# A change to a kernel

A Trainium2 kernel in Tile. Each change is traced through the code before it is run; then its result is given, and at the end why.

## The inputs

The reference program's inputs, by name, type and shape:

~~~text
x: float32 [8, 256, 320]
ctx_2048: float32 [8, 256, 512]
fside_S_0: float32 [256]
L0_xattn_Wq: float32 [320, 320]
L0_xattn_Wk: float32 [320, 512]
L0_xattn_Wv: float32 [320, 512]
L0_xattn_Wk_ip: float32 [320, 512]
L0_xattn_Wv_ip: float32 [320, 512]
L0_xattn_Wo: float32 [320, 320]
L0_xattn_bo: float32 [320]
L1_xattn_W_q: float32 [320, 320]
L1_xattn_W_k: float32 [512, 320]
L1_xattn_W_v: float32 [512, 320]
L1_xattn_W_k_ip: float32 [512, 320]
L1_xattn_W_v_ip: float32 [512, 320]
L1_xattn_W_out: float32 [320, 320]
L1_xattn_b_out: float32 [320]
~~~

## The kernel

This version passes the check below.

~~~python
from contextlib import ExitStack
import concourse.bass as bass
import concourse.tile as tile
from concourse import mybir
from concourse.masks import make_identity
from concourse._compat import with_exitstack
F32 = mybir.dt.float32
AF = mybir.ActivationFunctionType
ALU = mybir.AluOpType
AX = mybir.AxisListType
P = 128
B, S, C = 8, 256, 320
T, E = 256, 512
H, D = 20, 16
NE = E // P
CH = (0, 128, 192)
NC = len(CH)
QUADS = [(m, [8 * m + 2 * j + i for j in range(4)], i) for m in range(2) for i in range(2)]
QUADS += [(2, [16, 18, 17, 19], 2)]
NQ = len(QUADS)
NH = S // P
NPAIR = H // 2
HP = P // 2
QP = P // 4
TXT0 = 77
TXT1 = 252
NIP = T - TXT1
TC1 = TXT1 // 2
SCALE = 0.25
SEM_SCALE = 0.5
EPS2 = 1e-24
WV = D + NIP
W1 = WV + TC1
W2 = WV + TXT1
SHIFT = NQ + 1
@with_exitstack
def kernel_body(
    ctx: ExitStack,
    tc: tile.TileContext,
    x: bass.AP,
    xT: bass.AP,
    enc: bass.AP,
    encT: bass.AP,
    mask: bass.AP,
    WqT: bass.AP,
    WkT: bass.AP,
    WvT: bass.AP,
    WkipT: bass.AP,
    WvipT: bass.AP,
    WoT: bass.AP,
    bo: bass.AP,
    Wq1: bass.AP,
    Wk1: bass.AP,
    Wv1: bass.AP,
    Wkip1: bass.AP,
    Wvip1: bass.AP,
    Wo1: bass.AP,
    bo1: bass.AP,
    out: bass.AP,
):
    nc = tc.nc
    ET = mybir.EngineType
    ctx.enter_context(
        tc.manual_schedule(engines={ET.PE, ET.DVE, ET.Activation, ET.Pool})
    )
    const = ctx.enter_context(tc.tile_pool(name="const", bufs=1))
    io = ctx.enter_context(tc.tile_pool(name="io", bufs=2))
    bp = ctx.enter_context(tc.tile_pool(name="bp", bufs=2))
    work = ctx.enter_context(tc.tile_pool(name="work", bufs=3))
    small = ctx.enter_context(tc.tile_pool(name="small", bufs=2))
    PS = bass.MemoryType.PSUM
    ps_sc = ctx.enter_context(tc.tile_pool(name="ps_sc", bufs=1, space=PS))
    ps_mm = ctx.enter_context(tc.tile_pool(name="ps_mm", bufs=2, space=PS))
    ps_y = ctx.enter_context(tc.tile_pool(name="ps_y", bufs=2, space=PS))
    def mm_tile(name):
        return ps_mm.tile([P, 512], F32, tag="mm", name=name)
    def bc(ap, shape):
        return ap.to_broadcast(shape)
    def twice(*ts):
        for t in ts:
            nc.gpsimd.tensor_copy(t[:, :, C:], t[:, :, C - HP : C])
    def new_c(name, again=0):
        t = const.tile([P, NC, C + again], F32, tag=name, name=name)
        nc.gpsimd.memset(t[0:64, 2, :], 0.0)
        return t
    def new_e(name, pool=const, tag=None, again=0):
        return pool.tile([P, NE, C + again], F32, tag=tag or name, name=name)
    def load_c(t, w, eng):
        eng.dma_start(out=t[:, 0:2, 0:C], in_=w[0:256, :].rearrange("(m p) c -> p m c", p=P))
        eng.dma_start(out=t[64:128, 2, 0:C], in_=w[256:320, :])
    def load_e(t, w, eng):
        n = min(C, t.shape[2])
        eng.dma_start(out=t[:, :, 0:n], in_=w[:, 0:n].rearrange("(k p) c -> p k c", p=P))
    def load_part(t, at, w, c0, c1, eng):
        eng.dma_start(
            out=t[:, :, at : at + c1 - c0], in_=w[:, c0:c1].rearrange("(k p) c -> p k c", p=P)
        )
    def load_xT(b, eng):
        t = io.tile([P, NC, S], F32, tag="xT", name=f"xT_{b}", bufs=1)
        eng.dma_start(out=t[:, 0:2, :], in_=xT[b, 0:256, :].rearrange("(m p) s -> p m s", p=P))
        eng.dma_start(out=t[:, 2, :], in_=xT[b, CH[2] :, :])
        bat[b]["xT"] = t
    def load_encT(b, eng):
        t = io.tile([P, NE, T], F32, tag="encT", name=f"encT_{b}")
        eng.dma_start(out=t, in_=encT[b].rearrange("(k p) t -> p k t", p=P))
        bat[b]["encT"] = t
    def load_resid(b):
        r = bat[b]
        r["x"] = io.tile([P, NH, C], F32, tag="x", name=f"x_{b}", bufs=1)
        nc.sync.dma_start(out=r["x"], in_=x[b].rearrange("(n p) c -> p n c", p=P))
        for half in range(NH):
            nc.gpsimd.tensor_tensor(r["x"][:, half, :], r["x"][:, half, :], bo_b, ALU.add)
    bat = [{} for _ in range(B)]
    load_xT(0, nc.sync)
    load_encT(0, nc.sync)
    wq, wq1 = new_c("wq", HP), new_c("wq1", HP)
    wo, wo1 = new_c("wo"), new_c("wo1")
    wk, wkip = [
        [const.tile([P, NE, n], F32, tag=f"{name}{n}", name=f"{name}{n}") for n in (P, C + HP - P)]
        for name in ("wk", "wkip")
    ]
    wk1 = const.tile([P, NE, C - HP], F32, tag="wk1", name="wk1")
    wv, wvip, wv1 = new_e("wv"), new_e("wvip"), new_e("wv1", again=NIP)
    wkip1, wvip1 = new_e("wkip1", bp, "gv0", HP), new_e("wvip1", bp, "gv1")
    bo_b = const.tile([P, C], F32, tag="bo_b", name="bo_b")
    bo1_b = const.tile([P, C], F32, tag="bo1_b", name="bo1_b")
    load_c(wq, WqT, nc.scalar)
    load_part(wk[0], 0, WkT, 0, P, nc.scalar)
    load_part(wkip[0], 0, WkipT, 0, P, nc.scalar)
    load_e(wv, WvT, nc.sync)
    load_e(wvip, WvipT, nc.sync)
    for w, given in ((wk, WkT), (wkip, WkipT)):
        load_part(w[1], 0, given, P, C, nc.sync)
        load_part(w[1], C - P, Wk1, C - HP, C, nc.sync)
    zeros = work.tile([P, S], F32, tag="qz", name="zeros", bufs=2)
    nc.vector.memset(zeros, 0.0)
    ps = mm_tile("zeros")
    for i in range(4):
        nc.tensor.matmul(ps[:, :S], zeros[:, :P], zeros, start=True, stop=True)
    one = small.tile([P, 1], F32, tag="one", name="one", bufs=1)
    nc.vector.memset(one, 0.0)
    nc.scalar.activation(one, one, AF.Exp)
    ident = const.tile([P, P], F32, tag="ident", name="ident")
    make_identity(nc, ident)
    def band(t, parts, n, step):
        nc.gpsimd.memset(t, 1.0)
        nc.gpsimd.affine_select(
            out=t, in_=t, compare_op=ALU.is_ge, fill=0.0, base=0,
            pattern=[[-step, n]], channel_multiplier=1,
        )
        nc.gpsimd.affine_select(
            out=t, in_=t, compare_op=ALU.is_ge, fill=0.0, base=step - 1,
            pattern=[[step, n]], channel_multiplier=-1,
        )
    head_m = const.tile([P, 8], F32, tag="head_m", name="head_m")
    band(head_m, P, 8, D)
    quad_m = const.tile([P, 3], F32, tag="quad_m", name="quad_m")
    nc.vector.tensor_reduce(
        quad_m[:, 0:2], head_m.rearrange("p (j i) -> p i j", i=2), AX.X, ALU.add
    )
    nc.vector.tensor_tensor(quad_m[:, 2:3], head_m[:, 0:1], head_m[:, 2:3], ALU.add)
    for j in (5, 7):
        nc.vector.tensor_tensor(quad_m[:, 2:3], quad_m[:, 2:3], head_m[:, j : j + 1], ALU.add)
    tok_m = const.tile([P, 2], F32, tag="tok_m", name="tok_m")
    nc.gpsimd.memset(tok_m, 1.0)
    nc.gpsimd.affine_select(
        out=tok_m[:, 0:1], in_=tok_m[:, 0:1], compare_op=ALU.is_ge, fill=0.0,
        base=TXT0 - 1, pattern=[[0, 1]], channel_multiplier=-1,
    )
    nc.gpsimd.affine_select(
        out=tok_m[:, 1:2], in_=tok_m[:, 1:2], compare_op=ALU.is_ge, fill=0.0,
        base=-TXT0, pattern=[[0, 1]], channel_multiplier=1,
    )
    hn_m = const.tile([H * NIP, H], F32, tag="hn_m", name="hn_m")
    band(hn_m, H * NIP, H, NIP)
    def columns(w, k, m):
        if isinstance(w, list):
            w, m = (w[0], 0) if m == 0 else (w[1], m - 1)
        return w[:, k, m * P : (m + 1) * P]
    twice(wq)
    NB = B * NIP
    ipnT = const.tile([P, NE, NB], F32, tag="ipnT", name="ipnT")
    kipA = const.tile([P, NC, NB], F32, tag="kipA", name="kipA")
    vipA = const.tile([NB, C], F32, tag="vipA", name="vipA")
    ip = {}
    def ip_squares(_):
        ip["n"] = work.tile([NB, E], F32, tag="et1", name="ip_n", bufs=2)
        ip["rn"] = small.tile([NB, 1], F32, tag="ip_rn", name="ip_rn", bufs=1)
        nc.vector.tensor_tensor_reduce(
            ip["n"], ip_sb, ip_sb, op0=ALU.mult, op1=ALU.add,
            scale=1.0, scalar=0.0, accum_out=ip["rn"],
        )
        nc.vector.tensor_scalar_max(ip["rn"], ip["rn"], EPS2)
    def ip_norm(_):
        nc.scalar.activation(ip["rn"], ip["rn"], AF.Sqrt)
        nc.vector.reciprocal(ip["rn"], ip["rn"])
        nc.vector.tensor_scalar_mul(ip["n"], ip_sb, ip["rn"])
    def ip_T(_):
        ip["T"] = work.tile([P, NE, NB], F32, tag="aT", name="ipT", bufs=2)
        ps = mm_tile("ps_ipT")
        for i, src in enumerate((ip_sb, ip["n"])):
            for k in range(NE):
                nc.tensor.transpose(
                    ps[:, (i * NE + k) * NB : (i * NE + k + 1) * NB],
                    src[:, k * P : (k + 1) * P],
                    ident[:NB, :NB],
                )
        for i, dst in enumerate((ip["T"], ipnT)):
            nc.vector.tensor_copy(
                dst.rearrange("p k n -> p (k n)"), ps[:, i * NE * NB : (i + 1) * NE * NB]
            )
    def ip_k(m):
        ps = mm_tile(f"ps_kip_{m}")
        for k in range(NE):
            nc.tensor.matmul(
                ps[:, :NB],
                columns(wkip1, k, m),
                ip["T"][:, k, :],
                start=(k == 0),
                stop=(k == NE - 1),
            )
        nc.vector.tensor_copy(kipA[:, m, :], ps[:, :NB])
    def ip_v(_):
        ps = mm_tile("ps_vip")
        project_rows(ps[:NB, :C], lambda k: ip["T"][:, k, :], wvip1)
        nc.vector.tensor_copy(vipA, ps[:NB, :C])
    def project_q(dst, src, w, ms, name):
        ps = mm_tile(f"{name}_{ms[0]}")
        for n, m in enumerate(ms):
            for i in range(NC):
                nc.tensor.matmul(
                    ps[:, n * S : (n + 1) * S],
                    columns(w, i, m),
                    src[:, i, :],
                    start=(i == 0),
                    stop=(i == NC - 1),
                )
        nc.scalar.mul(
            dst[:, ms[0] : ms[-1] + 1, :].rearrange("p m s -> p (m s)"),
            ps[:, : len(ms) * S],
            SCALE,
        )
    def project_k(parts, m, name):
        ps = mm_tile(f"{name}_{m}")
        for w, t0, t1, rhs in parts:
            for k in range(NE):
                nc.tensor.matmul(
                    ps[:, t0:t1],
                    columns(w, k, m),
                    rhs(k),
                    start=(k == 0),
                    stop=(k == NE - 1),
                )
        return ps
    def project_rows(ps, lhsT, w):
        for k in range(NE):
            nc.tensor.matmul(ps, lhsT(k), w[:, k, :], start=(k == 0), stop=(k == NE - 1))
    def transposed(src, dst, name):
        ps = mm_tile(f"{name}_ps")
        for m, c0 in enumerate(CH):
            nc.tensor.transpose(ps[:, m * P : (m + 1) * P], src[:, c0 : c0 + P], ident)
        nc.vector.tensor_copy(dst, ps[:, : NC * P].rearrange("p (m s) -> p m s", m=NC))
    def project_out(aT, w, resid, dst, name):
        ps = mm_tile(f"{name}_o")
        for m in range(NC):
            nc.tensor.matmul(
                ps[:, :C], aT[:, m, :], w[:, m, :], start=(m == 0), stop=(m == NC - 1)
            )
        nc.vector.tensor_tensor(dst, ps[:, :C], resid, ALU.add)
    def attn_T(attn, name):
        aT = work.tile([P, NC, P], F32, tag="aT", name=f"{name}_aT", bufs=2)
        transposed(attn, aT, f"{name}_aT")
        return aT
    def masked_q(qT, u, name):
        m, _, i = QUADS[u]
        qz = work.tile([P, S], F32, tag="qz", name=f"{name}_qz", bufs=2)
        nc.gpsimd.tensor_scalar_mul(qz, qT[:, m, :], quad_m[:, i : i + 1])
        return qz
    def scores(qz, kT, u, name):
        sc = [ps_sc.tile([P, NH, T], F32, tag=f"sc{j}", name=f"{name}_{j}") for j in range(4)]
        for half in range(NH):
            for j in range(4):
                rows = slice(j * QP, (j + 1) * QP)
                nc.tensor.matmul(
                    sc[j][:, half, :],
                    qz[rows, half * P : (half + 1) * P],
                    kT(j)[rows, :],
                    start=True,
                    stop=True,
                )
        return sc
    def unit(layer, b, g, sc, home):
        name = f"{layer}_{b}_{g}"
        nmx = (P, 2, NH, 2) if layer == 0 else (P, 2, NH)
        def pairs(pool, shape, tag, bufs):
            return [
                pool.tile(list(shape), F32, tag=tag, name=f"{tag}_{name}_{x}", bufs=bufs)
                for x in range(2)
            ]
        return {
            "b": b,
            "g": g,
            "sc": sc,
            "nmx": pairs(small, nmx, f"nmx{layer}", 4),
            "e": pairs(work, (P, 2, NH, T), f"e{home}", 2 + home),
            "et": pairs(work, (P, 2, 2, NH, P), f"et{home}", 2),
        }
    def transposed_probs(u, j, tn, t0, copy=None):
        x, i = divmod(j, 2)
        ps = u["sc"][j][:tn].rearrange("p n t -> p (n t)")
        v = ps.rearrange("p (c n s) -> p c n s", c=2, n=NH)
        for c in range(2):
            for half in range(NH):
                nc.tensor.transpose(
                    v[:, c, half, :],
                    u["e"][x][:, i, half, t0 + c * tn : t0 + (c + 1) * tn],
                    ident,
                )
        copy = copy or (nc.vector.tensor_copy if j < 3 else nc.scalar.copy)
        copy(u["et"][x][:tn, i].rearrange("p c n s -> p (c n s)"), ps)
    q0 = const.tile([P, NC, S], F32, tag="q0", name="q0")
    k0 = const.tile([P, NC, T], F32, tag="k0", name="k0")
    v0 = [const.tile([P, 2, H, 2, D], F32, tag=f"v0_{i}", name=f"v0_{i}") for i in range(2)]
    for t in v0:
        nc.gpsimd.memset(t[:, 1, :, 0, :], 0.0)
    q1 = const.tile([P, NC, S], F32, tag="q1", name="q1")
    W_K1 = T + TC1 + NIP
    k1 = const.tile([P, 2, W_K1], F32, tag="k1", name="k1")
    k1c = [const.tile([P, W_K1], F32, tag=f"k1c_{i}", name=f"k1c_{i}") for i in range(2)]
    def l0_q(b, ms):
        project_q(q0, bat[b]["xT"], wq, ms, f"q0_{b}")
    kt = const.tile([P, NC, TXT0], F32, tag="kt", name="kt")
    def load_texts(b):
        t = io.tile([P, NE, 2, TXT0], F32, tag="texts", name=f"texts_{b}", bufs=1)
        for i in range(2):
            nc.sync.dma_start(
                out=t[:, :, i, :],
                in_=encT[b + 1 - i].rearrange("(k p) t -> p k t", p=P)[:, :, :TXT0],
            )
        bat[b]["texts"] = t
    def l0_k(b, m):
        encT_b = bat[b]["encT"]
        two, kept = b >= 2 and b % 2 == 0, b >= 2 and b % 2 == 1
        ip = lambda k: encT_b[:, k, TXT0:T]
        if two:
            t0 = TXT0
            text = bat[b]["texts"]
            parts = [
                (wk, 0, 2 * TXT0, lambda k: text[:, k, :, :].rearrange("p i t -> p (i t)")),
                (wkip, 2 * TXT0, TXT0 + T, ip),
            ]
        elif kept:
            t0 = -TXT0
            parts = [(wkip, 0, T - TXT0, ip)]
        else:
            t0 = 0
            parts = [(wk, 0, TXT0, lambda k: encT_b[:, k, :TXT0]), (wkip, TXT0, T, ip)]
        ps = project_k(parts, m, f"k0_{b}")
        first = TXT0 if kept else 0
        low, high, kc = slice(0, HP), slice(HP, P), k1c[b % 2]
        if m < 2:
            nc.scalar.copy(k0[:, m, first:T], ps[:, t0 + first : t0 + T])
            if kept:
                nc.gpsimd.tensor_copy(k0[:, m, :TXT0], kt[:, m, :])
        else:
            for rows in (low, high):
                nc.scalar.copy(k0[rows, m, first:T], ps[low, t0 + first : t0 + T])
                if kept:
                    nc.scalar.copy(k0[rows, m, :TXT0], kt[low, m, :])
            for rows in (low, high):
                nc.scalar.copy(kc[rows, NIP + first : T], ps[high, t0 + first : t0 + TXT1])
                if kept:
                    nc.scalar.copy(kc[rows, NIP : NIP + TXT0], kt[high, m, :])
        if two:
            nc.scalar.copy(kt[:, m, :], ps[:, :TXT0])
    def l0_v(b, i):
        ps = mm_tile(f"v0_{b}_{i}")
        cols = slice(0, P) if i < 2 else slice(P, T)
        project_rows(ps[:, :C], lambda k: bat[b]["encT"][:, k, cols], wv if i == 0 else wvip)
        v = ps[:, :C].rearrange("p (h d) -> p h d", d=D)
        if i < 2:
            nc.scalar.mul(v0[b % 2][:, 0, :, i, :], v, tok_m[:, i : i + 1])
        else:
            nc.scalar.copy(v0[b % 2][:, 1, :, 1, :], v)
    SPAN0 = ((0, TXT0), (TXT0, T))
    def l0_begin(b, g):
        u = unit(0, b, g, scores(qz[0], lambda j: k0[:, QUADS[g][0], :], g, f"sc0_{b}_{g}"), 0)
        u["den"] = small.tile([P, NH, 4, 2], F32, tag="den0", name=f"den0_{b}_{g}")
        return u
    def l0_max(u, x):
        for j in range(2):
            for a, (t0, t1) in enumerate(SPAN0):
                nc.vector.tensor_reduce(
                    u["nmx"][x][:, j, :, a],
                    u["sc"][2 * x + j][:, :, t0:t1],
                    AX.X,
                    ALU.max,
                    negate=True,
                )
    def l0_exp(u, x):
        for j in range(2):
            for half in range(NH):
                for a, (t0, t1) in enumerate(SPAN0):
                    nc.scalar.activation(
                        u["e"][x][:, j, half, t0:t1],
                        u["sc"][2 * x + j][:, half, t0:t1],
                        AF.Exp,
                        bias=u["nmx"][x][:, j, half, a : a + 1],
                        accum_out=u["den"][:, half, 2 * x + j, a : a + 1],
                    )
    def l0_transposed(u, j):
        transposed_probs(u, j, P, 0)
    def l0_values(u):
        name = f"{u['b']}_{u['g']}"
        o = ps_y.tile([P, S], F32, tag="y", name=f"oT_{name}")
        heads = QUADS[u["g"]][1]
        for c in range(2):
            for j, h in enumerate(heads):
                nc.tensor.matmul(
                    o[j * QP : (j + 1) * QP, :],
                    v0[u["b"] % 2][:, c, h, :, :].rearrange("p a d -> p (a d)"),
                    u["et"][j // 2][:, j % 2, c, :, :].rearrange("p n s -> p (n s)"),
                    start=(c == 0),
                    stop=(c == 1),
                )
        u["rden"] = small.tile([P, NH, 4, 2], F32, tag="rden0", name=f"rden0_{name}")
        nc.vector.reciprocal(u["rden"], u["den"])
        u["o"] = work.tile([P, S], F32, tag="oT", name=f"oT_sb_{name}", bufs=1)
        nc.scalar.copy(u["o"], o)
    def l0_attn(u):
        r = bat[u["b"]]
        m, _, i = QUADS[u["g"]]
        name = f"{u['b']}_{u['g']}"
        if u["g"] == 0:
            r["attn"] = work.tile([P, NH, C], F32, tag="attn0", name=f"attn0_{name}", bufs=1)
        ps = ps_y.tile([P, S], F32, tag="y", name=f"o0_{name}")
        for half in range(NH):
            nc.tensor.transpose(
                ps[:, half * P : (half + 1) * P], u["o"][:, half * P : (half + 1) * P], ident
            )
        rden = u["rden"]
        o = work.tile([P, NH, 4, 2, D], F32, tag="o0", name=f"o0_sb_{name}", bufs=1)
        nc.vector.tensor_tensor(
            o.rearrange("p n j a d -> p (n j a) d"),
            ps.rearrange("p (x d) -> p x d", d=D),
            bc(rden.rearrange("p n j a -> p (n j a)").unsqueeze(2), [P, NH * 8, D]),
            ALU.mult,
        )
        for half in range(NH):
            at = r["attn"][:, half, m * P : min(m * P + P, C)].rearrange(
                "p (j i d) -> p i j d", i=2, d=D
            )
            nc.gpsimd.tensor_tensor(
                at[:, i] if m < 2 else at,
                o[:, half, :, 0, :] if m < 2 else o[:, half, :, 0, :].rearrange("p (i j) d -> p i j d", i=2),
                o[:, half, :, 1, :] if m < 2 else o[:, half, :, 1, :].rearrange("p (i j) d -> p i j d", i=2),
                ALU.add,
            )
    def l0_attn_T(b, half):
        r = bat[b]
        r["aT", half] = attn_T(r["attn"][:, half, :], f"p0_{b}_{half}")
    def l0_out(b, half):
        r = bat[b]
        if half == 0:
            r["x1"] = bp.tile([P, NH, C], F32, tag="x1", name=f"x1_{b}")
        project_out(
            r["aT", half], wo, r["x"][:, half, :], r["x1"][:, half, :], f"p0_{b}_{half}"
        )
    def l1_kip(b, m, k):
        for c0 in (0, T + TC1):
            nc.gpsimd.tensor_copy(k[:, c0 : c0 + NIP], kipA[:, m, b * NIP : (b + 1) * NIP])
    def l1_k(b, m):
        encT_b = bat[b]["encT"]
        ps = project_k([(wk1, 0, TXT1, lambda k: encT_b[:, k, :TXT1])], m, f"k1_{b}")
        nc.scalar.copy(k1[:, m, NIP:T], ps[:, :TXT1])
        nc.scalar.copy(k1[:, m, T : T + TC1], ps[:, :TC1])
        l1_kip(b, m, k1[:, m, :])
        if m == 0:
            kc = k1c[b % 2]
            nc.gpsimd.tensor_copy(kc[:, T : T + TC1], kc[:, NIP : NIP + TC1])
            l1_kip(b, 2, kc)
    def l1_ip(b):
        nc.gpsimd.tensor_copy(wv1[:, :, C:], ipnT[:, :, b * NIP : (b + 1) * NIP])
    def l1_gram(b, c):
        r = bat[b]
        encT_b = r["encT"]
        if c == 0:
            r["gv"] = [
                bp.tile([TC1, NPAIR, w + 2 * WV], F32, tag=f"gv{i}", name=f"gv{i}_{b}")
                for i, w in enumerate((3 * TC1, TC1))
            ]
        gv = r["gv"][c]
        ps = mm_tile(f"g{c}_{b}")
        n = TXT1 - c * TC1
        for k in range(NE):
            nc.tensor.matmul(
                ps[:TC1, :n],
                encT_b[:, k, c * TC1 : (c + 1) * TC1],
                encT_b[:, k, c * TC1 : TXT1],
                start=(k == 0),
                stop=(k == NE - 1),
            )
        blocks = ((TC1, 2.0), (0, 1.0), (TC1, 2.0)) if c == 0 else ((0, 1.0),)
        for i, (t0, f) in enumerate(blocks):
            nc.scalar.mul(
                gv[:, 0, WV + i * TC1 : WV + (i + 1) * TC1], ps[:TC1, t0 : t0 + TC1], f
            )
        n = len(blocks) * TC1
        nc.gpsimd.tensor_copy(
            gv[:, 1:, WV : WV + n],
            bc(gv[:, 0, WV : WV + n].unsqueeze(1), [TC1, NPAIR - 1, n]),
        )
    def l1_v(b, c):
        r = bat[b]
        encT_b, gv = r["encT"], r["gv"][c]
        ps = mm_tile(f"v1_{b}_{c}")
        project_rows(
            ps[:TC1, : C + NIP], lambda k: encT_b[:, k, c * TC1 : (c + 1) * TC1], wv1
        )
        v = ps[:TC1, :C].rearrange("p (g a d) -> p g a d", a=2, d=D)
        for a, c0 in enumerate((0, gv.shape[2] - WV)):
            nc.scalar.copy(gv[:, :, c0 : c0 + D], v[:, :, a, :])
            nc.scalar.copy(
                gv[:, :, c0 + D : c0 + WV],
                bc(ps[:TC1, C : C + NIP].unsqueeze(1), [TC1, NPAIR, NIP]),
            )
    def l1_image(b):
        r = bat[b]
        rows = work.tile([H * NIP, C], F32, tag="attn1", name=f"vip_rows_{b}", bufs=3)
        for n in range(NIP):
            nc.sync.dma_start(
                out=rows[n : H * NIP : NIP, :],
                in_=bc(vipA[b * NIP + n : b * NIP + n + 1, :].unsqueeze(1), [1, H, C]),
            )
        r["vip"] = bp.tile([H * NIP, H, D], F32, tag="vip", name=f"vip_{b}", bufs=1)
        nc.gpsimd.tensor_tensor(
            r["vip"],
            rows.rearrange("p (h d) -> p h d", d=D),
            bc(hn_m.unsqueeze(2), [H * NIP, H, D]),
            ALU.mult,
        )
    def l1_xT(b):
        r = bat[b]
        r["x1T"] = io.tile([P, NC, S], F32, tag="xT", name=f"x1T_{b}", bufs=1)
        for half in range(NH):
            cols = slice(half * P, (half + 1) * P)
            transposed(r["x1"][:, half, :], r["x1T"][:, :, cols], f"x1T_{b}_{half}")
        for half in range(NH):
            nc.gpsimd.tensor_tensor(r["x1"][:, half, :], r["x1"][:, half, :], bo1_b, ALU.add)
    def l1_q(b, ms):
        project_q(q1, bat[b]["x1T"], wq1, ms, f"q1_{b}")
    def is_odd(u):
        return [QUADS[u][1][2 * x] % 2 for x in range(2)]
    def l1_begin(b, g, home):
        r = bat[b]
        if g == 0:
            r["den1"] = small.tile([P, NH, H], F32, tag="den1", name=f"den1_{b}")
            r["n2"] = small.tile([P, NH, H], F32, tag="n2", name=f"n2_{b}")
            r["num1"] = bp.tile([P, NH, H, WV], F32, tag="num1", name=f"num1_{b}")
            r["aip"] = bp.tile([P, NH, H, NIP], F32, tag="aip", name=f"aip_{b}")
        odd = is_odd(g)
        m = QUADS[g][0]
        k = k1[:, m, :] if m < 2 else k1c[b % 2]
        keys = (k[:, W_K1 - T :], k[:, :T])
        u = unit(1, b, g, scores(qz[1], lambda j: keys[odd[j // 2]], g, f"sc1_{b}_{g}"), home)
        u["t0"] = [NIP * o for o in odd]
        return u
    def l1_image_scores(u, x, j, copy):
        h, sc = QUADS[u["g"]][1][2 * x + j], u["sc"][2 * x + j]
        ip = 0 if u["t0"][x] else TXT1
        copy(bat[u["b"]]["aip"][:, :, h, :], sc[:, :, ip : ip + NIP])
    def l1_max(u, x, image=True, heads=range(2)):
        t0 = u["t0"][x]
        for j in heads:
            nc.vector.tensor_reduce(
                u["nmx"][x][:, j, :],
                u["sc"][2 * x + j][:, :, t0 : t0 + TXT1],
                AX.X,
                ALU.max,
                negate=True,
            )
            if image:
                l1_image_scores(u, x, j, nc.vector.tensor_copy)
    def l1_exp(u, x, heads=range(2)):
        t0 = u["t0"][x]
        for j in heads:
            h = QUADS[u["g"]][1][2 * x + j]
            for half in range(NH):
                nc.scalar.activation(
                    u["e"][x][:, j, half, t0 : t0 + TXT1],
                    u["sc"][2 * x + j][:, half, t0 : t0 + TXT1],
                    AF.Exp,
                    bias=u["nmx"][x][:, j, half : half + 1],
                    accum_out=bat[u["b"]]["den1"][:, half, h : h + 1],
                )
    def l1_transposed(u, j, copy=None):
        transposed_probs(u, j, TC1, u["t0"][j // 2], copy)
    def l1_values(u, j, halves=range(NH), copy=nc.vector.tensor_copy):
        r = bat[u["b"]]
        h = QUADS[u["g"]][1][j]
        g, odd = divmod(h, 2)
        et, gv, t0 = u["et"][j // 2][:TC1, j % 2], r["gv"], u["t0"][j // 2]
        full, part, into = slice(0, W2), slice(0, W1), slice(0, W1)
        v0, g0 = 0, WV
        if odd:
            full, part, into = slice(W1, W1 + W2), slice(WV, WV + W1), slice(TC1, W2)
            v0, g0 = TXT1, 0
        for half in halves:
            y = ps_y.tile([P, W2], F32, tag="y", name=f"y_{u['b']}_{half}_{h}")
            nc.tensor.matmul(
                y, et[:, 1 - odd, half, :], gv[0][:, g, full], start=True, stop=False
            )
            nc.tensor.matmul(
                y[:, into], et[:, odd, half, :], gv[1][:, g, part], start=False, stop=True
            )
            e = u["e"][j // 2][:, j % 2, half, t0 : t0 + TXT1]
            nc.vector.tensor_tensor_reduce(
                e, y[:, g0 : g0 + TXT1], e, op0=ALU.mult, op1=ALU.add,
                scale=1.0, scalar=0.0, accum_out=r["n2"][:, half, h : h + 1],
            )
            copy(r["num1"][:, half, h, :], y[:, v0 : v0 + WV])
    ALL = slice(0, H)
    def by_head(r, name, b):
        if name not in r:
            r[name] = small.tile([P, NH, H], F32, tag=name, name=f"{name}_{b}", bufs=1)
        return r[name]
    def by_n(t):
        n = t.shape[2]
        return bc(t.unsqueeze(3), [P, NH, n, NIP])
    def l1_den(b, hs=ALL):
        r = bat[b]
        den = r["den1"][:, :, hs]
        nc.vector.reciprocal(by_head(r, "rden1", b)[:, :, hs], den)
        nc.vector.tensor_tensor(by_head(r, "nrm", b)[:, :, hs], den, den, ALU.mult)
    def table(func):
        one = small.tile([P, 1], F32, tag="one", name="one", bufs=1)
        nc.scalar.activation(one, msk[:, 0:1], func)
    def l1_norm(b, hs=ALL):
        r = bat[b]
        n2 = r["n2"][:, :, hs]
        nrm = by_head(r, "nrm", b)[:, :, hs]
        nc.vector.scalar_tensor_tensor(nrm, nrm, EPS2, n2, ALU.mult, ALU.max)
        nc.scalar.activation(nrm, nrm, AF.Sqrt, scale=1.0 / SEM_SCALE**2)
        table(AF.Exp)
    def l1_fused(b, hs=ALL, eng=nc.gpsimd):
        r = bat[b]
        nrm = r["nrm"][:, :, hs]
        nc.vector.reciprocal(nrm, nrm)
        if "fus" not in r:
            r["fus"] = small.tile([P, NH, H, NIP], F32, tag="fus", name=f"fus_{b}", bufs=1)
        fus = r["fus"][:, :, hs, :]
        eng.tensor_tensor(fus, r["num1"][:, :, hs, D:], by_n(nrm), ALU.mult)
        eng.tensor_tensor(fus, fus, r["aip"][:, :, hs, :], ALU.add)
    def l1_fused_exp(b, hs=ALL, eng=nc.gpsimd):
        r = bat[b]
        fus, mx = r["fus"][:, :, hs, :], by_head(r, "mx", b)[:, :, hs]
        nc.vector.tensor_reduce(mx, fus, AX.X, ALU.max)
        eng.tensor_tensor(fus, fus, by_n(mx), ALU.subtract)
        f2 = fus.rearrange("p n h k -> p n (h k)")
        nc.scalar.activation(f2, f2, AF.Exp)
    def l1_probs(b, hs=ALL, eng=nc.gpsimd):
        r = bat[b]
        fus, g = r["fus"][:, :, hs, :], by_head(r, "gip", b)
        nc.vector.tensor_reduce(g[:, :, hs], fus, AX.X, ALU.add)
        nc.vector.reciprocal(g[:, :, hs], g[:, :, hs])
        for half in range(NH):
            eng.tensor_scalar_mul(g[:, half, hs], g[:, half, hs], msk[:, half : half + 1])
        eng.tensor_tensor(fus, fus, by_n(g[:, :, hs]), ALU.mult)
    def l1_text(b, hs=ALL):
        r = bat[b]
        if "attn1" not in r:
            r["attn1"] = [
                work.tile([P, C], F32, tag="attn1", name=f"attn1_{b}_{half}", bufs=3)
                for half in range(NH)
            ]
        for half in range(NH):
            nc.gpsimd.tensor_tensor(
                r["attn1"][half].rearrange("p (h d) -> p h d", d=D)[:, hs, :],
                r["num1"][:, half, hs, 0:D],
                bc(r["rden1"][:, half, hs].unsqueeze(2), [P, hs.stop - hs.start, D]),
                ALU.mult,
            )
    def l1_probs_T(b, hs=ALL, ps=None, shared=False):
        r = bat[b]
        rows = hs.stop * NIP
        if ps is None:
            ps = mm_tile(f"pT_{b}")
        for half in range(NH):
            nc.tensor.transpose(
                ps[:rows, half * P : (half + 1) * P],
                r["fus"][:, half, : hs.stop, :].rearrange("p h k -> p (h k)"),
                ident,
            )
        if "pT" not in r:
            r["pT"] = small.tile([H * NIP, NH * P], F32, tag="pT", name=f"pT_sb_{b}", bufs=1)
        if shared:
            for copy, cols in ((nc.vector.tensor_copy, slice(0, P)), (nc.scalar.copy, slice(P, 2 * P))):
                copy(r["pT"][:rows, cols], ps[:rows, cols])
        else:
            nc.vector.tensor_copy(r["pT"][:rows], ps[:rows, : NH * P])
    def l1_attn(b):
        r = bat[b]
        o = []
        for half in range(NH):
            o.append(mm_tile(f"ipo_{b}_{half}")[:, :C])
            nc.tensor.matmul(
                o[half],
                r["pT"][:, half * P : (half + 1) * P],
                r["vip"].rearrange("p h d -> p (h d)"),
                start=True,
                stop=True,
            )
        for half in range(NH):
            attn = r["attn1"][half]
            nc.vector.tensor_tensor(attn, attn, o[half], ALU.add)
    def l1_attn_T(b, half):
        r = bat[b]
        r["aT1", half] = attn_T(r["attn1"][half], f"p1_{b}_{half}")
    def l1_out(b, half):
        r = bat[b]
        osb = work.tile([P, C], F32, tag="attn1", name=f"osb_{b}_{half}", bufs=3)
        project_out(r["aT1", half], wo1, r["x1"][:, half, :], osb, f"p1_{b}_{half}")
        nc.sync.dma_start(out=out[b, half * P : (half + 1) * P, :], in_=osb)
    def l1_end(b, u):
        r = bat[b]
        first, last = slice(0, 16), slice(16, H)
        def tile(j, name):
            return ps_sc.tile([P, NH * S], F32, tag=f"sc{j}", name=f"end_{name}")
        def values(j, copy):
            for half in range(NH):
                l1_values(u, j, (half,), copy)
        def chunk(t, m):
            return t[:, CH[m] : CH[m] + P]
        def text(ps, ms):
            for i, m in enumerate(ms):
                for half in range(NH):
                    c0 = i * S + half * P
                    nc.tensor.matmul(
                        ps[:, c0 : c0 + P], chunk(r["attn1"][half], m), ident,
                        start=i == half == 0, stop=False,
                    )
        def image(ps, ms, hs):
            rows = hs.stop * NIP
            vip = r["vip"].rearrange("p h d -> p (h d)")[:rows]
            for i, m in enumerate(ms):
                nc.tensor.matmul(
                    ps[:, i * S : (i + 1) * S], chunk(vip, m), r["pT"][:rows],
                    start=False, stop=m == ms[-1],
                )
        def keep(ps, ms):
            n = len(ms)
            v = ps[:, : n * S].rearrange("p (m n s) -> p m n s", m=n, n=NH)
            for half, copy in enumerate((nc.vector.tensor_copy, nc.scalar.copy)):
                copy(aT[half][:, ms[0] : ms[0] + n, :], v[:, :, half, :])
        def project(half, m):
            nc.tensor.matmul(
                o[half][:, :C], aT[half][:, m, :], wo1[:, m, :], start=(m == 0), stop=(m == 2)
            )
        aT = [
            work.tile([P, NC, P], F32, tag="aT", name=f"end_aT_{half}", bufs=2)
            for half in range(NH)
        ]
        o = [tile(2 + half, f"o_{half}") for half in range(NH)]
        l1_norm(b, first)
        l1_text(b, first)
        values(0, nc.vector.tensor_copy)
        l1_fused(b, first)
        values(1, nc.vector.tensor_copy)
        l1_fused_exp(b, first)
        table(AF.Sqrt)
        values(2, nc.scalar.copy)
        l1_probs(b, first)
        values(3, nc.scalar.copy)
        l1_norm(b, last)
        l1_text(b, last)
        l1_probs_T(b, first, tile(1, "pT"))
        l1_fused(b, last, nc.vector)
        l1_fused_exp(b, last, nc.vector)
        sums = tile(0, "aT")
        text(sums, (0, 1))
        image(sums, (0, 1), first)
        keep(sums, (0, 1))
        sums = mm_tile("end_aT2")
        text(sums, (2,))
        l1_probs(b, last, nc.vector)
        project(0, 0)
        project(0, 1)
        project(1, 0)
        l1_probs_T(b, last, tile(1, "pT2"), True)
        project(1, 1)
        image(sums, (2,), last)
        keep(sums, (2,))
        for half, eng in enumerate((nc.sync, nc.scalar)):
            project(half, 2)
            osb = work.tile([P, C], F32, tag="attn1", name=f"osb_{b}_{half}", bufs=3)
            nc.vector.tensor_tensor(osb, o[half][:, :C], r["x1"][:, half, :], ALU.add)
            eng.dma_start(out=out[b, half * P : (half + 1) * P, :], in_=osb)
    msk = const.tile([P, NH], F32, tag="msk", name="msk")
    ip_sb = bp.tile([NB, E], F32, tag="num1", name="ip_sb")
    def load_late():
        load_e(wk1, Wk1, nc.gpsimd)
        load_e(wkip1, Wkip1, nc.gpsimd)
        load_e(wvip1, Wvip1, nc.gpsimd)
        for b in range(B):
            nc.gpsimd.dma_start(out=ip_sb[b * NIP : (b + 1) * NIP, :], in_=enc[b, TXT1:T, :])
        nc.gpsimd.dma_start(out=bo_b, in_=bo.partition_broadcast(P))
        load_e(wv1, Wv1, nc.gpsimd)
        load_c(wo, WoT, nc.gpsimd)
        load_c(wq1, Wq1, nc.gpsimd)
        load_c(wo1, Wo1, nc.gpsimd)
        nc.gpsimd.dma_start(out=bo1_b, in_=bo1.partition_broadcast(P))
        nc.gpsimd.dma_start(
            out=msk, in_=mask.rearrange("(n p) -> p n", p=P), allow_slow_non_contiguous=True
        )
    def fillers(n, place):
        b, s = divmod(n, NQ)
        ahead, now, last, old = b + 1, b, b - 1, b - 2
        plan = {
            (0, 0): [(l0_v, now, 2)],
            (0, 1): [(l0_q, now, (2,))],
            (0, 2): [(l0_attn_T, last, 0), (l1_image, old)],
            (0, 3): [(l0_attn_T, last, 1), (l0_out, last, 0), (l0_out, last, 1)],
            (0, 4): [(l1_k, last, 0)],
            (0, 5): [(l1_xT, last)],
            (0, 6): [(l1_q, last, (0, 1))],
            (1, 0): [(l0_k, now, 1)],
            (1, 1): [(l1_q, last, (2,))],
            (1, 4): [(l1_k, last, 1)],
            (1, 5): [(l1_ip, now), (l1_gram, now, 0)],
            (2, 0): [(l1_v, now, 0)],
            (2, 1): [(l1_gram, now, 1), (l1_den, old), (l1_norm, old)],
            (2, 2): [(l0_k, now, 2)],
            (2, 4): [(l0_v, ahead, 0), (l1_fused, old)],
            (2, 6): [(l1_fused_exp, old)],
            (3, 0): [(l1_v, now, 1)],
            (3, 3): [(l1_probs, old)],
            (3, 4): [(l0_q, ahead, (0, 1))],
            (3, 5): [(l1_probs_T, old), (l1_text, old), (l0_v, ahead, 1)],
            (4, 0): [(l0_k, ahead, 0)],
            (4, 1): [(l1_attn, old)],
            (4, 2): [(l1_attn_T, old, 0)],
            (4, 3): [(l1_attn_T, old, 1)],
            (4, 4): [(l1_out, old, 0)],
            (4, 5): [(l1_out, old, 1)],
        }
        if n <= NQ + 2:
            plan = (
                {
                    0: [(l0_v, 0, 0), (l0_v, 0, 1)],
                    1: [(l0_v, 0, 2)],
                },
                {
                    0: [(l0_k, 0, 1)],
                    1: [(l0_k, 0, 2)],
                    2: [(l0_q, 0, (2,))],
                },
                {
                    0: [(l1_gram, 0, 0), (l0_v, 1, 0)],
                    1: [(l0_k, 1, 0), (ip_squares, 0)],
                    2: [(ip_norm, 0)],
                },
                {
                    0: [(l0_v, 1, 1), (l0_q, 1, (0, 1))],
                    1: [(ip_T, 0), (l0_v, 1, 2)],
                    2: [(ip_v, 0)],
                },
                {
                    0: [(l1_ip, 0), (l1_v, 0, 0), (l1_v, 0, 1)],
                    1: [(ip_k, 0), (l1_gram, 0, 1)],
                    2: [(ip_k, 1)],
                },
                {
                    0: [(l0_k, 1, 1), (ip_k, 2), (l0_q, 1, (2,))],
                    1: [(l1_k, 0, 0)],
                    2: [(l0_attn_T, 0, 0), (l0_attn_T, 0, 1), (l0_out, 0, 0), (l0_out, 0, 1)],
                    5: [(l1_xT, 0)],
                    6: [(l1_q, 0, (0, 1))],
                },
                {
                    0: [(l1_k, 0, 1)],
                    1: [(l1_q, 0, (2,))],
                    2: [(l0_k, 1, 2)],
                    4: [(l1_ip, 1), (l1_gram, 1, 0)],
                    5: [(l1_gram, 1, 1)],
                },
                {
                    0: [(l1_v, 1, 0)],
                    4: [(l0_v, 2, 0)],
                },
            )[n]
            plan = {(s, at): f for at, f in plan.items()}
        for f, at, *args in plan.get((s, place), ()):
            if 0 <= at < B:
                f(at, *args)
    N0 = B * NQ
    def queries(layer, n):
        n -= SHIFT * layer
        if not 0 <= n < N0:
            return None
        b, g = divmod(n, NQ)
        return masked_q((q0, q1)[layer], g, f"sc{layer}_{b}_{g}")
    def part(f, u, *args):
        if u is not None:
            f(u, *args)
    def begin1(n):
        if qz[1] is None:
            return None
        return l1_begin(*divmod(n - SHIFT, NQ), 1 if n < N0 else n % 2)
    def both_layers(n, u, v1):
        u0 = l0_begin(*divmod(n, NQ))
        for pair in range(2):
            l0_max(u0, pair)
        l0_exp(u0, 0)
        late = n > NQ and n % NQ == 3
        if late:
            l0_exp(u0, 1)
        fillers(n, 0)
        if not late:
            l0_exp(u0, 1)
        part(l1_values, v1, 0, (0,))
        l0_transposed(u0, 0)
        part(l1_values, v1, 0, (1,))
        l0_transposed(u0, 1)
        part(l0_attn, u)
        fillers(n, 1)
        part(l1_values, v1, 1, (0,))
        l0_transposed(u0, 2)
        part(l1_values, v1, 1, (1,))
        l0_transposed(u0, 3)
        fillers(n, 2)
        part(l1_values, v1, 2)
        qz[1] = queries(1, n)
        qz[0] = queries(0, n + 1)
        fillers(n, 3)
        u1 = begin1(n)
        for pair in range(2):
            part(l1_max, u1, pair)
        part(l1_exp, u1, 0)
        fillers(n, 4)
        part(l1_exp, u1, 1)
        part(l1_values, v1, 3, (0,))
        part(l1_transposed, u1, 0)
        part(l1_transposed, u1, 1)
        fillers(n, 5)
        part(l1_values, v1, 3, (1,))
        part(l1_transposed, u1, 2)
        part(l1_transposed, u1, 3)
        fillers(n, 6)
        l0_values(u0)
        return u0, u1
    def layer_1(n, u, v1):
        fillers(n, 0)
        fillers(n, 1)
        part(l0_attn, u)
        u1 = begin1(n)
        if (n + 1 - SHIFT) % NQ:
            qz[1] = queries(1, n + 1)
        for pair in range(2):
            for j, copy in ((0, nc.vector.tensor_copy), (1, nc.scalar.copy)):
                l1_max(u1, pair, False, (j,))
                l1_exp(u1, pair, (j,))
                l1_values(v1, pair, (j,), copy)
            fillers(n, 2 + pair)
        for head in range(4):
            l1_image_scores(u1, head // 2, head % 2, nc.scalar.copy)
        fillers(n, 4)
        for pair in range(2):
            for head in (2 * pair, 2 * pair + 1):
                l1_transposed(u1, head, nc.scalar.copy)
            if n == N0 + SHIFT - 1 and pair:
                l1_den(B - 1)
            part(l1_values, v1, 2 + pair)
            fillers(n, 5 + pair)
        return None, u1
    l0_q(0, (0, 1))
    l0_k(0, 0)
    qz = [queries(0, 0), None]
    before = (None, None)
    for n in range(N0 + SHIFT):
        b, s = divmod(n, NQ)
        if s == 1 and 0 < b < B:
            load_resid(b)
        if s == (2 if b else 1) and b + 1 < B:
            load_encT(b + 1, nc.sync if b else nc.scalar)
        if s == 3 and b % 2 and b + 1 < B:
            load_texts(b + 1)
        if s == (3 if b else 2) and b + 1 < B:
            load_xT(b + 1, nc.sync if b else nc.scalar)
        before = (both_layers if n < N0 else layer_1)(n, *before)
        if n + 1 == N0 or n >= N0 and (n + 1 - SHIFT) % NQ == 0:
            qz[1] = queries(1, n + 1)
        if n == 0:
            load_late()
            twice(wkip1, wq1)
            load_resid(0)
    l1_end(B - 1, before[1])
_OUTS = [((B, S, C), "float32")]
def kernel(**inputs):
    import numpy as _np
    import concourse.bacc as _bacc
    import concourse.tile as _tile
    from concourse import mybir as _mybir
    from concourse.bass_utils import run_bass_kernel_spmd as _run
    def get(name):
        return _np.asarray(inputs[name])
    x, enc = get("x"), get("ctx_2048")
    given = {
        "x": x,
        "xT": x.transpose(0, 2, 1),
        "enc": enc,
        "encT": enc.transpose(0, 2, 1),
        "mask": get("fside_S_0"),
        "WqT": get("L0_xattn_Wq").T,
        "WkT": get("L0_xattn_Wk").T,
        "WvT": get("L0_xattn_Wv").T,
        "WkipT": get("L0_xattn_Wk_ip").T,
        "WvipT": get("L0_xattn_Wv_ip").T,
        "WoT": get("L0_xattn_Wo").T,
        "bo": get("L0_xattn_bo"),
        "Wq1": get("L1_xattn_W_q"),
        "Wk1": get("L1_xattn_W_k"),
        "Wv1": get("L1_xattn_W_v"),
        "Wkip1": get("L1_xattn_W_k_ip"),
        "Wvip1": get("L1_xattn_W_v_ip"),
        "Wo1": get("L1_xattn_W_out"),
        "bo1": get("L1_xattn_b_out"),
    }
    nc = _bacc.Bacc("TRN2", target_bir_lowering=False, num_devices=1)
    arrays, args = {}, []
    for name, a in given.items():
        a = _np.ascontiguousarray(a)
        arrays[f"in_{name}_dram"] = a
        args.append(
            nc.dram_tensor(
                f"in_{name}_dram", a.shape, _mybir.dt.from_np(a.dtype), kind="ExternalInput"
            ).ap()
        )
    for i, (shape, dtype) in enumerate(_OUTS):
        dt = _mybir.dt.from_np(_np.dtype(dtype))
        args.append(nc.dram_tensor(f"out_{i}_dram", shape, dt, kind="ExternalOutput").ap())
    with _tile.TileContext(nc) as tc:
        kernel_body(tc, *args)
    r = _run(nc, [arrays], core_ids=[0])
    got = tuple(r.results[0][f"out_{i}_dram"] for i in range(len(_OUTS)))
    return got[0]
~~~

## The check

Each version is built for the chip and then run in the instruction-level simulator with its race detector on. The run must end, and the outputs must be finite and agree with the reference within bounds. A version can fail by a data race, a semaphore race, a deadlock, NaN or inf, wrong values, a read of memory that it has not written, or a refusal by the build. The simulator fills memory that was never written with NaN and refuses most reads of bytes that still belong to an earlier tile. Tile gives a tile its slot at its first write; tiles of one tag take their slots in the order in which the code first writes them, while other ready work may be reordered; a deadlock over slots is found when the kernel is built.

## Change 1, to the kernel above

~~~diff
--- before.py
+++ after.py
@@ -889,6 +889,23 @@
                 },
             )[n]
             plan = {(s, at): f for at, f in plan.items()}
+        if b % 2 == 0 and b >= 2 and ahead < B:
+            plan[3, 4] = [(l0_q, ahead, (0,))]
+            plan[4, 0] = [(l0_q, ahead, (1,)), (l0_k, ahead, 0)]
+        if (b, s) == (1, 4):
+            plan[4, 4] = [(l0_v, ahead, 2)]
+        if (b, s) == (2, 0):
+            plan[0, 0], plan[0, 1] = plan[0, 1], []
+        if b == B - 1:
+            plan[0, 1] = []
+            plan[2, 2] = []
+            plan[2, 4] = [(l0_q, now, (2,)), (l1_fused, old)]
+            plan[3, 0] = [(l0_k, now, 2)]
+            plan[3, 4] = [(l1_k, now, 0)]
+            plan[4, 0] = [(l1_v, now, 1)]
+        if b == B:
+            plan[0, 4] = [(l1_k, last, 1)]
+            plan[1, 4] = []
         for f, at, *args in plan.get((s, place), ()):
             if 0 <= at < B:
                 f(at, *args)
@@ -911,7 +928,7 @@
         for pair in range(2):
             l0_max(u0, pair)
         l0_exp(u0, 0)
-        late = n > NQ and n % NQ == 3
+        late = n > NQ and n % NQ == (3 if n < N0 - NQ else 4)
         if late:
             l0_exp(u0, 1)
         fillers(n, 0)
~~~

### Trace

**Step 1. The diff, hunk by hunk.**
- `b % 2 == 0 and b >= 2 and ahead < B` (b = 2, 4, 6): the two q0 chunks of the next batch are split between places (3,4) and (4,0). Touches q0, `mm` PSUM slots, xT.
- `(b, s) == (1, 4)`: `l0_v(2, 2)` at n = 9, place 4. Touches `v0[0]`, encT_2.
- `(b, s) == (2, 0)`: at n = 10 place 0 takes the list of place 1, which becomes empty. Touches q0 chunk 2 and v0.
- `b == B - 1`: for batch 7, (0,1) and (2,2) are emptied; `l0_q(7, (2,))` goes to (2,4), `l0_k(7, 2)` to (3,0), `l1_k(7, 0)` to (3,4), `l1_v(7, 1)` to (4,0). Touches xT, q0, k0, k1, k1c, gv.
- `b == B`: `l1_k(7, 1)` at n = 40 place 4; (1,4) emptied. Touches `k1[:, 1]`.
- `late`: from n = 35 on the index is 4, not 3. It orders the second `l0_exp` against `fillers(n, 0)`.

**Step 2. Split of q0 for b = 2, 4, 6.** Does chunk 1, now written in unit s = 4, overwrite a live value or arrive late? With `QUADS`, m is 0, 0, 1, 1, 2. `qz[0] = queries(0, n + 1)` reads chunk 1 for g = 2 in unit s = 1 and for g = 3 in unit s = 2. At n = 14 (b = 2, s = 4) the old chunk 1 was last read at n = 12, and the new one is first read at n = 16. Chunk 0 is written at n = 13, place 4, after place 3, where the query for g = 4 reads chunk 2; it is next read at n = 14. `project_q` with `ms = (1,)` writes 256 columns of an `mm` tile and copies to `dst[:, 1:2, :]`; shapes agree. The source xT_3 was loaded before unit 13 by `load_xT(b + 1, ...)`. Its last reader remains `l0_q(3, (2,))` at n = 15, place 1, before `l1_xT` at place 5. This part is in order.

**Step 3. n = 9 and n = 10.** Is `l0_v(2, 2)` lost or doubled? At n = 9, n > NQ + 2 = 7, so the generic plan holds; the replaced (4,4) entry was `(l1_out, old, 0)` with old = -1, which `if 0 <= at < B` skips. `v0[0]` was last read by `l0_values` of batch 0 at n = 4, and encT_2 is loaded before n = 7. At n = 10 the tuple assignment evaluates the right side first, so place 0 gets `[(l0_q, now, (2,))]`. `l0_v(2, 2)` runs once. Chunk 2 of q0 was last read at n = 8. Nothing is broken.

**Step 4. Batch 7, k and v moves.** `l0_k(7, 2)` at n = 38, place 0 writes `k0[:, 2]`, read by `l0_begin` at n = 39. It also fills `k1c[1]`, whose previous reader is batch 5, g = 4, at n = 25 + 4 + 6 = 35. `l1_k(7, 0)` at n = 38, place 4 copies from kc inside `if m == 0`, after place 0. It overwrites `k1[:, 0]`, last used by batch 6 for g = 0, 1 at n = 36, 37; n = 38 uses m = 1. `l1_k(7, 1)` at n = 40, place 4 follows batch 6's g = 3 at n = 39 and precedes batch 7's g = 2 at n = 43. At n = 40 the old (0,4) entry would also have been `l1_k(7, 0)`, so dropping it there loses nothing. `l1_v(7, 1)` at n = 39 precedes `l1_values` of batch 7, whose first unit begins at n = 41. All these close.

**Step 5. Batch 7, `l0_q(7, (2,))` at (2,4), that is n = 37.** Is q0 chunk 2 in time? The query for g = 4 is formed at n = 38 after place 2, so yes for q0. Is its source still alive? The source is `bat[7]["xT"]`, allocated by
`t = io.tile([P, NC, S], F32, tag="xT", name=f"xT_{b}", bufs=1)`.
The same tag with one slot is used by
`r["x1T"] = io.tile([P, NC, S], F32, tag="xT", name=f"x1T_{b}", bufs=1)`.
The order of first writes by hand:
- n = 33 (b = 6, s = 3): `load_xT(7)` writes xT_7, after x1T_5, which was written at n = 30 and last read at n = 31.
- n = 34: `l0_q(7, (1,))` reads xT_7.
- n = 35, place 5: `(0, 5): [(l1_xT, last)]` with last = 6 first-writes x1T_6. No hunk alters (0,5).
- n = 35, place 6: `l1_q(6, (0, 1))` reads x1T_6 on TensorE.
- n = 36, place 1: `l1_q(6, (2,))` reads x1T_6.
- n = 37, place 4: `l0_q(7, (2,))` reads xT_7 on TensorE.

Before the change the last reader of xT_7 was at n = 35, place 1, before place 5. Now it comes two units after the tile that must replace xT_7.

**Step 6. Can the scheduler escape this?** A tile's release depends on all its accessors, so the slot of xT_7 is free only after the nine chunk-2 matmul accesses of n = 37. The first write of x1T_6 is a VectorE copy in `transposed`, which waits for that release. `tc.manual_schedule(engines={ET.PE, ET.DVE, ET.Activation, ET.Pool})` names TensorE and VectorE, so the written order stands there. On TensorE the `l1_q(6, (0, 1))` matmuls, which need x1T_6, stand ahead of the n = 37 matmuls. The cycle is: x1T_6 copy → release of xT_7 → `l0_q(7, (2,))` → earlier TensorE work `l1_q(6)` → x1T_6 copy. The tag has one slot, so no second buffer breaks it. The `xT` tag cannot be regranted out of order, since tiles of one tag are first written in code order.

**Step 7. `late`.** For n = 39 only the position of `l0_exp(u0, 1)` relative to place 0 moves; it reads `sc2`, `sc3` and `nmx`, written earlier in the unit. Place 0 there is `l1_v(7, 1)`, which touches none of them. At n = 38 the exponentials follow `l0_k(7, 2)`, whose k0 chunk 2 is not read by g = 3. Harmless.

**Step 8. Weighing.** The remaining moves respect their buffers. The one fault is the late read of xT_7 across x1T_6 in a single-slot tag, and it holds on every schedule. Because a slot cycle is found while the kernel is built, no stale read or wrong value is reached. The forecast is a deadlock over the `xT` slot.

Verdict before the run: it deadlocks (chance of passing: 3 in 100).

### Result

The version deadlocked.

~~~text
DeadlockException: Deadlock detected!
Tile x1T_6_7756 (needed by I-7761, InstTensorCopy from kernel.py::262) is waiting for a slot of tag 'xT' of pool 'io' (bufs=1); all of that tag's slots are held by xT_7_7111.
If the tiles on a line above must be live at the same time, raise bufs= for their tag or give some of them another tag.
  line 1058, in kernel: with _tile.TileContext(nc) as tc:
~~~

## Trying a fix

Steps 5 and 6 found this: x1T_6 waits for the one `xT` slot that xT_7 holds until `l0_q(7, (2,))` at n = 37. The repair puts that read before n = 35, place 5; place 4 does so and keeps place 1 empty.

~~~diff
--- before.py
+++ after.py
@@ -900,5 +900,5 @@
             plan[0, 1] = []
             plan[2, 2] = []
-            plan[2, 4] = [(l0_q, now, (2,)), (l1_fused, old)]
+            plan[0, 4] = [(l1_k, last, 0), (l0_q, now, (2,))]
             plan[3, 0] = [(l0_k, now, 2)]
             plan[3, 4] = [(l1_k, now, 0)]
~~~

The last read of xT_7 now stands at n = 35, place 4, ahead of x1T_6 on TensorE, so the slot cycle is gone. Chunk 2 of q0 was last read at n = 33 and is next read at n = 38. The generic (2,4) list still supplies `l1_fused`, and its `l0_v` for batch 8 is skipped. No tile or buffer is added. The remaining risk is a second fault among the batch 7 moves. Chance of passing: 93 in 100.

The patched version passed the check.

The run confirms that reading xT_7 before x1T_6 is written ends the slot cycle; it does not single out the other moves, and the patched version was not run on a chip. The patch cures the fault for the check and gives up only the delay of `l0_q(7, (2,))` to n = 37. Place 1 at n = 35 would also do. The build message itself names raising `bufs=` or giving another tag, but the pools of this kernel leave too little SBUF for a second `xT` slot of 3,072 bytes.

## Why change 1 failed

With `bufs=1`, `load_xT` and `l1_xT` share one slot, so every reader of a batch's xT must be ordered before the next x1T is first written. One slot per live tile follows from the code and the message; that tiles of a tag come in written order is in the check's text. In the passing kernel, place 1 coming before place 5 protected them. That the `l1_q` matmuls close the cycle is likely, read from the code.

On a chip. The build stops while the instructions are being ordered, so no program exists and nothing reaches a chip.

The trace in hindsight. The verdict before the run was right. Step 5 decided it, by listing writers and readers of `xT` unit by unit, and step 6 closed the cycle.

Step 6 has one false count: "the nine chunk-2 matmul accesses". `project_q` with `ms = (2,)` loops once over `ms` and three times over `range(NC)`, so there are three. The cycle does not depend on it.

Step 6 also infers from the arguments of `manual_schedule` that written order stands on TensorE and VectorE; what that call does is not printed. The message confirms the waiting copy and the holder. The patched version still carries the moves of steps 2, 3, 4 and 7, so in that version the check raised nothing against them.

To carry over. When a filler is moved to a later place, list for each tile it reads the later first write under the same tag that needs its slot; with `bufs=1` that is the next one. A reader placed after that write deadlocks the build if it is queued behind that write or behind work needing the new tile.
